# A change to a kernel

A Trainium2 kernel in raw Bass. Each change is traced through the code before it is run; then its result is given, and at the end why.

## The inputs

From the reference program:

~~~python
kernel_name = 'mk_adj_resnorm_d2_adj_r2_647bff'
_drawn_inputs = setup_inputs
def setup_inputs(seed: int=0):
    np.random.seed(seed)
    _w = jnp.asarray
    def _rec_inputs():
        import jax
        import jax.numpy as jnp
        _gk = jax.random.key(seed)
        x = -0.0002928 + 1 * jax.random.normal(jax.random.fold_in(_gk, 1), (2048, 512), jnp.float32)
        _w = (1.0 + jnp.arange(2048, dtype=jnp.float32)) ** (-0.5)
        _w = _w / _w.mean()
        _pij = jnp.clip(0.0078125 * _w[:, None] * _w[None, :], 0.0, 1.0)
        _a = jax.random.uniform(jax.random.fold_in(_gk, 2), (2048, 2048)) < _pij
        _af = _a.astype(jnp.float32)
        adj = _af
        return (x, adj)
    x, adj = _rec_inputs()
    def _L0_gnn_setup():
        import jax, jax.numpy as jnp
        import numpy as np
        N = 2048
        D_IN = 512
        H = 16
        DH = D_IN // H
        ALPHA = 0.2
        MASK_VAL = -65500.0
        key = jax.random.key(seed)
        ks = jax.random.split(key, 7)
        x = jax.random.normal(ks[0], (N, D_IN), dtype=jnp.float32)
        adj = jax.random.randint(ks[1], (N, N), 0, 2).astype(jnp.float32)
        s = 1.0 / np.sqrt(D_IN)
        W_seq = jax.random.normal(ks[2], (D_IN, D_IN), dtype=jnp.float32) * s
        a1 = jax.random.normal(ks[3], (DH,), dtype=jnp.float32) / np.sqrt(DH)
        a2 = jax.random.normal(ks[4], (DH,), dtype=jnp.float32) / np.sqrt(DH)
        W_out = jax.random.normal(ks[5], (D_IN, D_IN), dtype=jnp.float32) * s
        b_out = jax.random.normal(ks[6], (D_IN,), dtype=jnp.float32) * 0.01
        return {'x': x, 'adj': adj, 'W_seq': W_seq, 'a1': a1, 'a2': a2, 'W_out': W_out, 'b_out': b_out}
    _L0_gnn_all = _L0_gnn_setup()
    _L0_gnn_in = {k: v for k, v in _L0_gnn_all.items() if k in ('W_seq', 'a1', 'a2', 'W_out', 'b_out')}
    del _L0_gnn_all
    def _L1_gnn_setup():
        import jax, jax.numpy as jnp
        import numpy as np
        N = 4096
        D = 512
        def adjacent_mat(adj):
            adj = adj + jnp.eye(adj.shape[0], dtype=adj.dtype)
            deg = jnp.sum(adj, axis=1)
            dinv = jnp.where(deg > 0, deg ** (-0.5), 0.0).astype(adj.dtype)
            return dinv[:, None] * adj * dinv[None, :]
        key = jax.random.key(seed)
        k1, k2 = jax.random.split(key)
        x = jax.random.normal(k1, (N, D), dtype=jnp.float32)
        Coefficient2 = 1e-08 * jnp.ones((N, N), dtype=jnp.float32)
        A = jax.random.uniform(k2, (N, N), dtype=jnp.float32)
        return {'x': x, 'Coefficient2': Coefficient2, 'A': A}
    _L1_gnn_all = _L1_gnn_setup()
    _L1_gnn_in = {k: v for k, v in _L1_gnn_all.items() if k in ()}
    del _L1_gnn_all
    return {'x': x, 'adj': adj, 'L0_gnn_W_seq': _L0_gnn_in['W_seq'], 'L0_gnn_a1': _L0_gnn_in['a1'], 'L0_gnn_a2': _L0_gnn_in['a2'], 'L0_gnn_W_out': _L0_gnn_in['W_out'], 'L0_gnn_b_out': _L0_gnn_in['b_out']}
def setup_inputs(seed=0):
    import zlib
    import numpy as np
    out = dict(_drawn_inputs(seed))
    spreads = {}
    factors = {}
    for name, (base, spread) in spreads.items():
        noise = np.random.default_rng([zlib.crc32(name.encode()), seed]).standard_normal(out[name].shape)
        drawn = base * np.exp(spread * noise) if base else spread * noise
        out[name] = jnp.asarray(drawn.astype(out[name].dtype))
    for name, factor in factors.items():
        out[name] = (out[name] * factor).astype(out[name].dtype)
    return out
~~~

## The kernel

This version passes the check below. Parts that the changes do not touch are left out, as marked.

~~~python
import numpy as np
# ... lines 2 to 8 stand in the diff
    N, D = x.shape
    NT = N // P
    H = 16
    DH = D // H
    DV = DH + 1
    KC = D // P
    SLOPE = 0.2
    EPS = 1e-5
    BIG = 2.0 ** 60
    SPLIT = 2.0 ** 11
    UNSPLIT = 1.0 / SPLIT
    TOP = 2.0 ** 14
# ... lines 21 to 34 stand in the diff
        def sb(name, shape, dt):
            return ctx.enter_context(nc.sbuf_tensor(name, shape, dt))
        def sem(name):
            return ctx.enter_context(nc.semaphore(name))
        MT = sb("MT", [P, NT, N], bf16)
        SEQ = sb("SEQ", [P, NT, H, DV], f32)
        X1 = SEQ[:, :, :, :].rearrange("p t h d -> p t (h d)")
        RG = sb("RG", [P, 8192], f32)
        adj_f = RG[:, 0:2 * N].rearrange("p (u n) -> p u n", u=2)
        G = RG[:, :].bitcast(bf16).rearrange("p (s n) -> p s n", s=NG)
# ... lines 45 to 51 stand in the diff
        WS = RZ[:, 4096:6144].rearrange("p (k d) -> p k d", k=KC)
        xs = RZ[:, 6144:7168].rearrange("p (u d) -> p u d", u=2)
        xT = RZ[:, 7168:8192].rearrange("p (u d) -> p u d", u=2)
        WO = RZ[:, 4096:6144].rearrange("p (k d) -> p k d", k=KC)
        wk = RZ[:, 0:4096].rearrange("p (b u d) -> p b u d", b=4, u=2)
        hT, xr, vv, ee = wk[:, 0], wk[:, 1], wk[:, 2], wk[:, 3]
        wk2 = RZ[:, 6144:8192].rearrange("p (b u d) -> p b u d", b=2, u=2)
        rr, v2x = wk2[:, 0], wk2[:, 1]
        PNB = 2 * NT * 6 * DV
        RP = sb("RP", [P, 3 * NT * P], f32)
        assert PNB // 2 + NT * 5 * DV <= 3 * NT * P
        PN = RP[:, 0:PNB // 2].bitcast(f16).rearrange("p (u t c d) -> p u t c d", u=2, t=NT, c=6)
        o = PNB // 2
        T = RP[:, o:o + NT * 2 * DV].rearrange("p (t e d) -> p t e d", t=NT, e=2)
        o += NT * 2 * DV
        V2 = RP[:, o:o + NT * 2 * DV].rearrange("p (t e d) -> p t e d", t=NT, e=2)
        o += NT * 2 * DV
# ... lines 69 to 74 stand in the diff
        HC = W5[:, 2:4, :]
        s1T = W5[0:H, :, :].rearrange("p k d -> p (k d)")
        lw, yw = W5[:, 0:2, :], W5[:, 2:4, :]
        idf = sb("idf", [P, P], f32)
        idb = sb("idb", [P, P], bf16)
        id2 = sb("id2", [P, P], bf16)
        mone = sb("mone", [P, 1], f32)
        ones = sb("ones", [P, NT], bf16)
# ... lines 83 to 93 stand in the diff
        EMP = sb("EMP", [P, NT], f32)
        DINV = sb("DINV", [P, NT], f32)
        DSX = sb("DSX", [P, NT], f32)
        DSZ = sb("DSZ", [P, NT], f32)
        DSL = sb("DSL", [P, NT], f32)
        NEr = sb("NEr", [NT, P], bf16)
        RD = sb("RD", [P, NT], f32)
        AV = sb("AV", [P, 2, DH], f32)
        WA = sb("WA", [P, KC, 2 * H], f32)
        bst = sb("bst", [P, 2, 6], f32)
        mv = sb("mv", [P, 2, 2], f32)
        vps = sb("vps", [P, 2], f32)
        rstd = sb("rstd", [P, 2], f32)
        mhalf = sb("mhalf", [P, NT], f32)
        RMAX = bass.bass_isa.ReduceOp.max
        pb = [ctx.enter_context(nc.psum_tensor(f"bank{i}", [P, 512], f32)) for i in range(8)]
        consts = sem("consts")
        wseq_in = sem("wseq_in")
        a_in = sem("a_in")
        x_in = [sem(f"x_in{u}") for u in range(2)]
        adj_in = [sem(f"adj_in{u}") for u in range(2)]
        xT_ps = sem("xT_ps")
        xT_sb = sem("xT_sb")
# ... lines 117 to 119 left out
        seq_sb = sem("seq_sb")
        s_sb = sem("s_sb")
        adjb_done = sem("adjb_done")
        mask_done = sem("mask_done")
        col_ps = sem("col_ps")
        mtA_ps = sem("mtA_ps")
        mtB_ps = sem("mtB_ps")
        mtA_sb = sem("mtA_sb")
        mtB_sb = sem("mtB_sb")
# ... lines 129 to 135 stand in the diff
        s1T_sb = sem("s1T_sb")
        s1_stored = sem("s1_stored")
        texp_in = sem("texp_in")
        texp_out = sem("texp_out")
        tabs_done = sem("tabs_done")
# ... lines 141 to 148 left out
        pn_ready = sem("pn_ready")
        z_ready = sem("z_ready")
        g_ready = sem("g_ready")
        g_used = sem("g_used")
        lo_out = sem("lo_out")
        bank_free = sem("bank_free")
# ... lines 155 to 157 left out
        deg_done = sem("deg_done")
# ... lines 159 to 190 left out
        class Steps:
            def __init__(self, s):
                self.s, self.n, self.made = s, 0, 0
            def mark(self, ins):
                ins.then_inc(self.s, 1)
                self.n = self.n + 1
                self.made = self.made + 1
            def wait(self, eng):
                eng.wait_ge(self.s, self.n)
            def enter(self, i, start, per):
                self.base, self.start, self.per, self.made = self.n, start, per, 0
                self.n = i * per + (self.base - start * per)
            def leave(self, end):
                assert self.made == self.per
                self.n = self.base + (end - self.start) * self.per
        block = ctx.enter_context(nc.Block())
        DS = bass.ds
        def sums(b, n):
# ... lines 209 to 231 stand in the diff
            sp.dma_start(nonempty_row.rearrange("(t p) -> t p", p=P), NEr[:, :]).then_inc(ne_stored, 16)
            sp.wait_ge(s1_stored, 16)
# ... lines 234 to 249 stand in the diff
            sp.dma_start(BB, b_out.rearrange("(o d) -> o d", o=1).broadcast_to([P, D])).then_inc(bb_in, 16)
            def load_xr(t, u):
                sp.dma_start(xr[:, u, :], x[DS(t * P, P), :]).then_inc(xr_in[u], 16)
            def load_ap(t, u):
                sp.dma_start(APN[:, u, :, :],
                             adj.rearrange("(t p) i -> p t i", p=P)[:, :, DS(t * P, P)]).then_inc(ap_in[u], 16)
            sp.wait_ge(g_ready, H * NT)
            for u in range(2):
                load_xr(u, u)
            sp.wait_ge(g_used, H * NT + NG)
            sp.wait_ge(hid_done, H)
            for u in range(2):
                load_ap(u, u)
            with sp.Fori(1, NT // 2) as p:
                for u in range(2):
                    t = p * 2 + u
                    sp.wait_ge(var_done, t - 1)
                    load_xr(t, u)
            with sp.Fori(1, NT // 2) as p:
                for u in range(2):
                    t = p * 2 + u
                    sp.wait_ge(s2_done, t - 1)
                    load_ap(t, u)
            with sp.Fori(0, NT // 2) as p:
                for u in range(2):
                    t = p * 2 + u
                    sp.wait_ge(out_ready, t + 1)
                    sp.dma_start(out[DS(t * P, P), :], yw[:, u, :]).then_inc(out_st[u], 16)
            for u in range(2):
                sp.wait_ge(out_st[u], 16 * (NT // 2))
        @block.gpsimd
        def _(gp):
            own = Steps(pool)
            own.mark(gp.memset(idf[:, :], 0.0))
            own.mark(gp.memset(idb[:, :], 0.0))
            own.mark(gp.memset(id2[:, :], 0.0))
            own.mark(gp.memset(mone[:, :], -1.0))
# ... lines 287 to 299 stand in the diff
                if not first:
                    gp.wait_ge(g_used, h * NT + (NG - NT))
# ... lines 302 to 307 stand in the diff
                    gp.tensor_tensor(V2[:, :, e, :], seq_h, w, ALU.mult).then_inc(v2_ready, 1)
            def combine(h, first=False):
                gp.wait_ge(bank_free, h * NB + 2 * NB)
                for e, tab in enumerate((AA, BBT)):
                    w = tab[:, DS(h, 1), :].rearrange("p o t -> p (o t)").unsqueeze(2).broadcast_to([P, NT, DV])
                    own.mark(gp.tensor_tensor(T[:, :, e, :], T[:, :, e, :], w, ALU.mult))
                own.wait(gp)
                if not first:
                    gp.wait_ge(hid_done, h)
                gp.tensor_tensor(ND[:, :, :], T[:, :, 0, :], T[:, :, 1, :], ALU.add).then_inc(comb_ready, 1)
# ... lines 318 to 320 left out
            gp.wait_ge(deg_done, 1)
            gp.tensor_tensor(DINV[:, :], DINV[:, :], mhalf[:, :], ALU.pow).then_inc(pow_done, 1)
# ... lines 323 to 335 left out
            def rstd_of(t, u, ready, done):
                gp.wait_ge(ready, t + 1)
                gp.tensor_tensor(rstd[:, u:u + 1], vps[:, u:u + 1], mhalf[:, 0:1], ALU.pow).then_inc(done, 1)
            def x_minus_1(t, u):
                gp.wait_ge(xr_in[u], (t - u) * 8 + 16)
                gp.tensor_tensor(xr[:, u, :], xr[:, u, :], mone[:, :].broadcast_to([P, D]), ALU.add).then_inc(xm_done, 1)
# ... lines 342 to 346 left out
            own.wait(gp)
            own.mark(gp.tensor_tensor(S2P[:, 0, :, :], APN[:, 0, :, :], MT[:, :, 0:P], ALU.add))
            own.wait(gp)
            gp.tensor_tensor(S2P[:, 0, 0, :], S2P[:, 0, 0, :], id2[:, :], ALU.add).then_inc(s2_done, 1)
            rstd_of(0, 0, var_done, rstd_done)
            rstd_of(1, 1, var_done, rstd_done)
            with gp.Fori(1, NT // 2) as p:
                for u in range(2):
                    x_minus_1(p * 2 + u, u)
                    rstd_of(p * 2 + u, u, var_done, rstd_done)
            with gp.Fori(0, NT // 2) as p:
                for u in range(2):
                    rstd_of(p * 2 + u, u, var2_done, rstd2_done)
# ... lines 360 to 366 stand in the diff
                    last = tr(pb[u][:, k * P:(k + 1) * P], xs[:, u, k * P:(k + 1) * P], idf[:, :])
                last.then_inc(xT_ps, 1)
            def seq_product(t, u, bank_used=True, bank4_used=True, wa=False):
                pe.wait_ge(xT_sb, t + 1)
# ... lines 371 to 377 stand in the diff
                if bank4_used:
                    pe.wait_ge(s_sb, t)
                for k in range(KC):
                    last = mm(pb[4][:, 0:2 * H], xT[:, u, k * P:(k + 1) * P], WA[:, k, :], start=(k == 0), stop=(k == KC - 1))
                last.then_inc(s_ps, 1)
            def mask_tiles(t, u, banks_used=True):
                pe.wait_ge(adjb_done, t + 1)
                for j in range(NT):
                    last = mm(pb[7][:, j:j + 1], adj_b[:, u, j * P:(j + 1) * P], ones[:, 0:1], start=False, stop=True,
                              skip_group_check=True)
                last.then_inc(col_ps, 1)
                pe.wait_ge(mask_done, t + 1)
# ... lines 390 to 395 stand in the diff
                        last = tr(bk[:, jj * P:(jj + 1) * P], mask_b[:, u, j * P:(j + 1) * P], idb[:, :])
                    last.then_inc(ps, 1)
# ... lines 398 to 403 stand in the diff
            seq_product(1, 1, False)
            x_transpose(2, 0)
            mask_tiles(1, 1)
            with pe.Fori(1, NT // 2 - 1) as p:
                for u in range(2):
# ... lines 409 to 418 left out
            pe.wait_ge(seq_sb, NT)
            for t in range(NT):
                last = tr(pb[t // 4][0:H, (t % 4) * P:(t % 4 + 1) * P], S1[:, :, t], idf[:, :])
                if t % 4 == 3:
                    last.then_inc(s1T_ps, 1)
            tr(pb[4][0:NT, 0:P], EMP[:, :], idf[:, :]).then_inc(ne_ps, 1)
            pe.wait_ge(s1T_sb, KC)
            pe.wait_ge(ne_sb, 1)
# ... lines 427 to 450 stand in the diff
                for k in range(KC):
                    last = tr(pb[u][:, k * P:(k + 1) * P], HC[:, u, k * P:(k + 1) * P], idf[:, :])
                last.then_inc(hT_ps, 1)
            def out_product(t, u, bank_used=True):
                pe.wait_ge(hT_sb, t + 1)
                if bank_used:
                    pe.wait_ge(v_added, t - 1)
                for k in range(KC):
                    last = mm(pb[2 + u][:, :], hT[:, u, k * P:(k + 1) * P], WO[:, k, :], start=(k == 0), stop=(k == KC - 1))
                last.then_inc(o_ps, 1)
# ... lines 461 to 478 left out
            def product(t, u, free, free_at, ready, moving, done, each=None):
# ... lines 480 to 482 left out
                for j in range(NT):
                    if each is not None:
                        pe.wait_ge(each, j + 1)
                    for l in range(2):
                        last = mm(pb[4 + 2 * u + l][:, :], S2P[:, u, j, :], moving[:, l, j, :],
                                  start=(j == 0), stop=(j == NT - 1))
                last.then_inc(done, 1)
# ... lines 490 to 497 left out
            with pe.Fori(1, NT // 2) as p:
# ... lines 499 to 502 left out
        def _(sc):
            A = nc.scalar.activation
            def cast_adj(t, u, fresh=False):
                sc.wait_ge(adj_in[u], (t - u) * 8 + 16)
                if not fresh:
                    sc.wait_ge(col_ps, t - 1)
                    sc.wait_ge(mask_done, t - 1)
# ... lines 510 to 517 stand in the diff
            cast_adj(0, 0, True)
            cast_adj(1, 1, True)
            evacuate(0, 0)
            with sc.Fori(1, NT // 2) as p:
                for u in range(2):
                    cast_adj(p * 2 + u, u)
                    evacuate(p * 2 + (u - 1), 1 - u)
            evacuate(NT - 1, 1)
            for k in range(KC):
                sc.wait_ge(s1T_ps, k + 1)
                A(s1T[:, k * 512:(k + 1) * 512], pb[k][0:H, :], ACT.Copy, scale=-BIG).then_inc(s1T_sb, 1)
            sc.wait_ge(texp_in, 1)
            A(FF, EE, ACT.Exp, scale=SLOPE).then_inc(act, 1)
            A(AA, AA, ACT.Exp, scale=1.0 - SLOPE).then_inc(act, 1)
            A(BBT, BBT, ACT.Exp, scale=SLOPE - 1.0).then_inc(act, 1)
            sc.wait_ge(act, 3)
            A(EE, EE, ACT.Exp).then_inc(texp_out, 1)
            def low_sums(h, first=False):
                sc.wait_ge(g_used, h * NT + (NT + NG))
                if not first:
                    sc.wait_ge(comb_ready, h)
                for b in range(NB):
                    n = min(IB, NT - b * IB)
                    A(T[:, b * IB:b * IB + n, :, :], sums(b, n)[:, :, :, 1, :], ACT.Copy, scale=UNSPLIT).then_inc(lo_out, 1)
# ... lines 542 to 548 stand in the diff
                    if j in ACTZ:
                        n = ACTZ.index(j)
                        if n >= NZ:
                            sc.wait_ge(g_ready, h * NT + (ACTZ[n - NZ] + 1))
# ... lines 553 to 572 stand in the diff
                if not fresh:
                    sc.wait_ge(o_ps, t - 1)
                A(hT[:, u, :], pb[u][:, :], ACT.Copy).then_inc(hT_sb, 1)
            def copy_hid(t, u, fresh=False):
                if not fresh:
                    sc.wait_ge(hT_ps, t - 1)
                A(HC[:, u, :].rearrange("p (h d) -> p h d", d=DH),
                  SEQ[:, DS(t, 1), :, 0:DH].rearrange("p o h d -> p (o h) d"), ACT.Copy).then_inc(hc_done, 1)
            def elu_exp(t, u):
                sc.wait_ge(v_added, t + 1)
                A(ee[:, u, :], vv[:, u, :], ACT.Exp).then_inc(ex_done, 1)
            def high_x(t, u):
                sc.wait_ge(v2x_done, t + 1)
                A(XH[:, 0, DS(t, 1), :].rearrange("p o d -> p (o d)"), v2x[:, u, :], ACT.Copy, scale=UNSPLIT).then_inc(xh_done, 1)
            sc.wait_ge(g_ready, H * NT)
            sc.wait_ge(hid_done, H)
            sc.wait_ge(g_used, H * NT + NG)
            copy_hid(0, 0, True)
            copy_hid(1, 1, True)
            move_hT(0, 0, True)
            copy_hid(2, 0)
            move_hT(1, 1, True)
            def first_layer(t, u, n=None):
                if n is None or n < NT - 1:
# ... lines 597 to 612 stand in the diff
                if not fresh:
                    sc.wait_ge(yv_done, t - 1)
                A(lw[:, u, :], pb[5 + 2 * u][:, :], ACT.Copy, scale=DSL[:, DS(t, 1)]).then_inc(yl_done, 1)
            def high_z(t, u):
                sc.wait_ge(yv_done, t + 1)
                A(ZH[:, 0, DS(t, 1), :].rearrange("p o d -> p (o d)"), yw[:, u, :], ACT.Copy, scale=UNSPLIT).then_inc(zh_done, 1)
            sc.wait_ge(xl_done, NT)
# ... lines 620 to 622 left out
            with sc.Fori(1, NT // 2) as p:
# ... lines 624 to 626 left out
            def low_o(t, u, free, free_at):
                sc.wait_ge(o2_ps, t + 1)
                sc.wait_ge(free, free_at)
                A(lw[:, u, :], pb[5 + 2 * u][:, :], ACT.Copy, scale=UNSPLIT / ZS).then_inc(ol_done, 1)
            for u in range(2):
                low_o(u, u, yv_done, NT)
            with sc.Fori(1, NT // 2) as p:
                for u in range(2):
                    low_o(p * 2 + u, u, ov_done, p * 2 + (u - 1))
        @block.vector
        def _(ve):
            V = nc.vector
# ... lines 639 to 644 stand in the diff
                own.wait(ve)
# ... lines 646 to 655 stand in the diff
                own.mark(V.tensor_scalar(EMP[:, DS(t, 1)], RS[:, u:u + 1], 0.0, None, ALU.is_equal))
                V.tensor_copy(ROW[:, DS(t, 1)], RS[:, u:u + 1]).then_inc(row_done, 1)
                own.wait(ve)
                if not fresh:
                    ve.wait_ge(mtB_ps, t - 1)
                V.tensor_scalar(mask_b[:, u, :], adj_b[:, u, :], EMP[:, DS(t, 1)], None, ALU.max).then_inc(mask_done, 1)
                ve.wait_ge(s_ps, t + 1)
                V.tensor_copy(TAB[:, 0:2, :, DS(t, 1)].rearrange("p e h o -> p e (h o)"),
# ... lines 664 to 673 stand in the diff
            move_xT(0, 0, True)
# ... lines 675 to 690 stand in the diff
            ve.wait_ge(row_done, NT)
            own.mark(V.tensor_tensor(ROW[:, :], pb[7][:, 0:NT], ROW[:, :], ALU.add))
            own.wait(ve)
# ... lines 694 to 702 stand in the diff
            own.mark(V.tensor_scalar(BBT, AA, 0.0, None, ALU.max))
            own.wait(ve)
            own.mark(V.tensor_scalar(AA, AA, 0.0, None, ALU.min))
            own.wait(ve)
            V.tensor_scalar(S2, S2, BIG, None, ALU.mult).then_inc(texp_in, 1)
            own.mark(V.tensor_copy(SEQ[:, :, :, DH], VM[:, :].unsqueeze(1).broadcast_to([P, NT, H])))
            own.mark(V.reciprocal(RV[:, :], VM[:, :]))
            own.wait(ve)
            own.mark(V.tensor_scalar(RV[:, :], RV[:, :], TOP * SPLIT, None, ALU.mult))
            own.wait(ve)
            rvb = RV[:, :].unsqueeze(2).broadcast_to([P, H, NT])
            ve.wait_ge(texp_out, 1)
            own.mark(V.tensor_tensor(EE, EE, rvb, ALU.mult))
            own.mark(V.tensor_tensor(FF, FF, rvb, ALU.mult))
            own.wait(ve)
            V.memset(RD[:, :], 1.0).then_inc(tabs_done, 1)
            def low_operands(h, u):
# ... lines 720 to 722 left out
                own.wait(ve)
                V.tensor_scalar(PN[:, u, :, 2:4, :].rearrange("p t c d -> p t (c d)"),
                                PN[:, u, :, 4:6, :].rearrange("p t c d -> p t (c d)"), -1.0, None, ALU.mult).then_inc(pn_ready, 1)
            def high_sums(h):
                for b in range(NB):
                    n = min(IB, NT - b * IB)
                    ve.wait_ge(lo_out, h * NB + (b + 1))
                    V.tensor_tensor(T[:, b * IB:b * IB + n, :, :], sums(b, n)[:, :, :, 0, :], T[:, b * IB:b * IB + n, :, :],
                                    ALU.add).then_inc(bank_free, 1)
            def hidden_head(h):
                ve.wait_ge(comb_ready, h + 1)
                own.mark(V.reciprocal(RD[:, :], ND[:, :, DH]))
                own.wait(ve)
                V.scalar_tensor_tensor(SEQ[:, :, DS(h, 1), 0:DH].rearrange("p t o d -> p t (o d)"), ND[:, :, 0:DH],
                                       VM[:, DS(h, 1)], RD[:, :].unsqueeze(2).broadcast_to([P, NT, DH]),
                                       ALU.mult, ALU.mult).then_inc(hid_done, 1)
            def att_head(h, u, first=False, last=False):
                ve.wait_ge(s1b_in[u], (h - u) * 8 + 16)
                ve.wait_ge(kb_ready, h + 1)
                for j in range(NT):
                    s = (u * NT + j) % NG
                    ve.wait_ge(g_used, h * NT + (j + 1))
                    if j in ACTZ:
                        n = ACTZ.index(j)
                        ve.wait_ge(z_ready, h * NV + (n + 1))
                        V.tensor_tensor(G[:, s, :], Z[:, (u * NV + n) % NZ, :], MT[:, j, :], ALU.min).then_inc(g_ready, 1)
                    else:
                        V.scalar_tensor_tensor(G[:, s, :], S1B[:, u, :], KB[:, u, j:j + 1], MT[:, j, :],
                                               ALU.is_lt, ALU.mult).then_inc(g_ready, 1)
                    if j == AT_SUMS and not first:
                        high_sums(h - 1)
                    if j == AT_LOW and not last:
                        low_operands(h + 1, 1 - u)
                    if j == AT_HID and not first:
                        hidden_head(h - 1)
# ... lines 758 to 809 left out
            def first_layer(t, u, n=None):
                if n is None or n < NT:
                    add_bias(t, u)
                if n is None or 3 <= n:
                    low_x(t - 3, 1 - u)
                def before():
                    if n is None or 2 <= n < NT + 2:
                        normalise(t - 2, u)
                if n is None or 1 <= n <= NT:
                    elu_and_add(t - 1, 1 - u, before)
                else:
                    before()
# ... lines 822 to 874 left out
            def o_sum(t, u, between, fresh=False):
# ... lines 876 to 879 left out
                own.wait(ve)
                V.tensor_tensor(yw[:, u, :], yw[:, u, :], X1[:, DS(t, 1), 0:D].rearrange("p o d -> p (o d)"), ALU.add).then_inc(ov_done, 1)
                ve.wait_ge(ov_done, t + 1)
                norm_stats(yw[:, u, :], u, var2_done, between)
            def o_norm(t, u):
                ve.wait_ge(rstd2_done, t + 1)
                V.tensor_scalar(yw[:, u, :], yw[:, u, :], mv[:, u, 0:1], rstd[:, u:u + 1], ALU.subtract, ALU.mult).then_inc(out_ready, 1)
# ... lines 887 to 901 left out
def kernel(**inputs):
    import numpy as _np
    import concourse.bacc as _bacc
    from concourse import mybir as _mybir
    from concourse.bass_utils import run_bass_kernel_spmd as _run
    nc = _bacc.Bacc("TRN2", target_bir_lowering=False, num_devices=1)
    arrays, args = {}, []
    for name in _INS:
        a = _np.ascontiguousarray(inputs[name])
        arrays[f"in_{name}_dram"] = a
        args.append(nc.dram_tensor(f"in_{name}_dram", a.shape, _mybir.dt.from_np(a.dtype), kind="ExternalInput").ap())
    for i, (shape, dtype) in enumerate(_OUTS):
        dt = _mybir.dt.from_np(_np.dtype(dtype))
# ... lines 915 to 920 stand in the diff
~~~

## The check

Each version is built for the chip and then run in the instruction-level simulator with its race detector on. The run must end, and the outputs must be finite and agree with the reference within bounds. A version can fail by a data race, a semaphore race, a deadlock, NaN or inf, wrong values, a read of memory that it has not written, or a refusal by the build. The simulator fills memory that was never written with NaN and refuses most reads of bytes that still belong to an earlier tile.

## Change 1, to the kernel above

~~~diff
--- before.py
+++ after.py
@@ -2,7 +2,7 @@
 import concourse.bass as bass
 from concourse import mybir
 from contextlib import ExitStack
-def gat_then_normalised_adjacency(nc, x, adj, w_seq, a1, a2, w_out, b_out, out, s1_rows, nonempty_row):
+def gat_then_normalised_adjacency(nc, x, adj, w_seq, a1, a2, w_out, b_out, out, s1_rows, nonempty_row, xt_tiles):
     f32, bf16, f16 = mybir.dt.float32, mybir.dt.bfloat16, mybir.dt.float16
     ALU, ACT, AX = mybir.AluOpType, mybir.ActivationFunctionType, mybir.AxisListType
     P = 128
@@ -21,14 +21,19 @@
     XS = 2.0 ** 9
     ZS = 2.0 ** 4
     NG = 8
-    NZ = 4
+    NZ = 3
+    HP = 4
+    PAIRS = (H - HP) // 2
+    CP = 2 * DH
+    SEQ_AT = (4, 5, 7, 8, 10, 11, 13, 14)
     DIRECT = (3, 7, 11, 15)
     NV = NT - len(DIRECT)
     IB = 3
     NB = -(-NT // IB)
     HALF = NT // 2
+    assert len(SEQ_AT) == HALF
     ACTZ = [j for j in range(NT) if j not in DIRECT]
-    AT_SUMS, AT_HIGH, AT_LOW, AT_HID = 5, 8, 10, 13
+    AT_SEQ, AT_SUMS, AT_HIGH, AT_LOW, AT_HID = 4, 5, 8, 10, 13
     assert (2 * NV) % NZ == 0 and (2 * NT) % NG == 0
     ctx = ExitStack()
     with ctx:
@@ -45,7 +50,8 @@
         XH = RG[:, :].bitcast(f16).rearrange("p (l t d) -> p l t d", l=2, t=NT)
         RZ = sb("RZ", [P, 8192], f32)
         ZH = RZ[:, :].bitcast(f16).rearrange("p (l t d) -> p l t d", l=2, t=NT)
-        Z = RZ[:, 0:4096].bitcast(bf16).rearrange("p (s n) -> p s n", s=NZ)
+        Z = RZ[:, 0:NZ * N // 2].bitcast(bf16).rearrange("p (s n) -> p s n", s=NZ)
+        XT2 = RZ[:, NZ * N // 2:NZ * N // 2 + 2 * D].rearrange("p (u d) -> p u d", u=2)
         S1B = RZ[:, 4096:8192].rearrange("p (u n) -> p u n", u=2)
         adj_b = RZ[:, 0:2048].bitcast(bf16).rearrange("p (u n) -> p u n", u=2)
         mask_b = RZ[:, 2048:4096].bitcast(bf16).rearrange("p (u n) -> p u n", u=2)
@@ -69,6 +75,10 @@
         ND = RP[:, o:o + NT * DV].rearrange("p (t d) -> p t d", t=NT)
         APN = RP[:, 0:2 * NT * P].rearrange("p (u t i) -> p u t i", u=2, t=NT)
         S2P = RP[:, 2 * NT * P:3 * NT * P].bitcast(bf16).rearrange("p (u t i) -> p u t i", u=2, t=NT)
+        WP = sb("WP", [P, KC, CP], f32)
+        WSQ = RG[:, 4096:4096 + KC * D].rearrange("p (k d) -> p k d", k=KC)
+        XSQ = RG[:, 6144:6144 + D]
+        XNt = RG[:, 6144 + D:6144 + D + 2]
         W5 = sb("W5", [P, 4, D], f32)
         WAtmp = W5[:, :, :].rearrange("p k (h d) -> p (k h) d", d=DH)
         BB = W5[:, 0, :]
@@ -83,11 +93,15 @@
         NEB = sb("NEB", [P, N], bf16)
         TAB = sb("TAB", [P, 6, H, NT], f32)
         S1, S2, EE, FF, AA, BBT = (TAB[:, i] for i in range(6))
-        VMT = T[:, :, 0, 0:H]
+        XN = sb("XN", [P, NT], f32)
+        XM = sb("XM", [P, 2], f32)
         VM = sb("VM", [P, H], f32)
-        C2 = sb("C2", [P, H], f32)
+        RMX = sb("RMX", [P, H + 1], f32)
+        C2 = RMX[:, 0:H]
         RV = sb("RV", [P, H], f32)
-        red = sb("red", [P, 2, H], f32)
+        red = sb("red", [P, H + 1], f32)
+        onesf = sb("onesf", [P, P], f32)
+        half = sb("half", [P, H], f32)
         KB = sb("KB", [P, 2, NT], f32)
         RS = sb("RS", [P, 2], f32)
         ROW = sb("ROW", [P, NT], f32)
@@ -129,7 +143,16 @@
         dve = sem("dve_step")
         pool = sem("pool_step")
         act = sem("act_step")
-        vm_done = sem("vm_done")
+        wsq_done = sem("wsq_done")
+        wn_ps = sem("wn_ps")
+        wn_max = sem("wn_max")
+        wn_done = sem("wn_done")
+        xn_done = sem("xn_done")
+        xT_st = [sem(f"xT_st{u}") for u in range(2)]
+        xt2_in = [sem(f"xt2_in{u}") for u in range(2)]
+        wp_in = sem("wp_in")
+        seqp_ps = sem("seqp_ps")
+        seqp_sb = sem("seqp_sb")
         red_done = sem("red_done")
         allred = sem("allred")
         s1T_ps = sem("s1T_ps")
@@ -209,23 +232,31 @@
             return pb[b][:, 0:n * 4 * DV].rearrange("p (i e l d) -> p i e l d", i=n, e=2, l=2)
         @block.sync
         def _(sp):
+            def load_x(t, u):
+                sp.dma_start(xs[:, u, :], x[DS(t * P, P), :]).then_inc(x_in[u], 16)
+            load_x(0, 0)
             sp.dma_start(WS, w_seq.rearrange("(k p) d -> p k d", p=P)).then_inc(wseq_in, 16)
             for i, a in enumerate((a1, a2)):
                 sp.dma_start(AV[:, i, :], a.rearrange("(o d) -> o d", o=1).broadcast_to([P, DH])).then_inc(a_in, 16)
-            def load_x(t, u):
-                sp.dma_start(xs[:, u, :], x[DS(t * P, P), :]).then_inc(x_in[u], 16)
+            load_x(1, 1)
             def load_adj(t, u):
                 sp.dma_start(adj_f[:, u, :], adj[DS(t * P, P), :]).then_inc(adj_in[u], 16)
+            def store_xT(t, u):
+                sp.wait_ge(xT_sb, t + 1)
+                sp.dma_start(xt_tiles[:, DS(t, 1), :].rearrange("p o d -> p (o d)"), xT[:, u, :]).then_inc(xT_st[u], 16)
             for u in range(2):
-                load_x(u, u)
                 load_adj(u, u)
             with sp.Fori(1, NT // 2) as p:
                 for u in range(2):
                     t = p * 2 + u
+                    sp.wait_ge(xn_done, t - 1)
                     sp.wait_ge(xT_ps, t - 1)
                     load_x(t, u)
                     sp.wait_ge(adjb_done, t - 1)
                     load_adj(t, u)
+                    store_xT(t - 2, u)
+            for u in range(2):
+                store_xT(NT - 2 + u, u)
             sp.wait_ge(s1T_sb, KC)
             sp.dma_start(s1_rows[:, :], s1T).then_inc(s1_stored, 16)
             sp.wait_ge(ne_sb, 1)
@@ -234,16 +265,40 @@
             def load_s1(h, u):
                 sp.dma_start(S1B[:, u, :], s1_rows[DS(h, 1), :].broadcast_to([P, N])).then_inc(s1b_in[u], 16)
             sp.wait_ge(s_ps, NT)
+            sp.wait_ge(xn_done, NT)
+            for u in range(2):
+                sp.wait_ge(xT_st[u], 16 * (NT // 2))
             load_s1(0, 0)
             load_s1(1, 1)
             sp.wait_ge(ne_stored, 16)
             sp.dma_start(NEB[:, :], nonempty_row.rearrange("(o n) -> o n", o=1).broadcast_to([P, N])).then_inc(ne_in, 16)
-            with sp.Fori(1, H // 2) as p:
-                for u in range(2):
-                    h = p * 2 + u
-                    sp.wait_ge(z_ready, h * NV - NV)
-                    sp.wait_ge(g_ready, h * NT - NT)
-                    load_s1(h, u)
+            def next_s1(h, u):
+                sp.wait_ge(z_ready, h * NV - NV)
+                sp.wait_ge(g_ready, h * NT - NT)
+                load_s1(h, u)
+            def load_xt2(t):
+                sp.dma_start(XT2[:, t % 2, :], xt_tiles[:, t, :]).then_inc(xt2_in[t % 2], 16)
+            def load_wp(q):
+                sp.dma_start(WP[:, :, :], w_seq.rearrange("(k p) d -> p k d", p=P)[:, :, DS(q * CP, CP)]).then_inc(wp_in, 16)
+            sp.wait_ge(mtA_ps, NT)
+            sp.wait_ge(mtB_ps, NT)
+            load_wp(HP // 2)
+            for t in range(NT):
+                if t >= 2:
+                    sp.wait_ge(seqp_ps, t - 1)
+                load_xt2(t)
+                if t % HALF == HALF - 1:
+                    next_s1(2 + t // HALF, t // HALF)
+            with sp.Fori(1, PAIRS) as p:
+                sp.wait_ge(seqp_ps, p * NT)
+                load_wp(p + HP // 2)
+                for t in range(NT):
+                    sp.wait_ge(seqp_ps, p * NT + (t - 1))
+                    load_xt2(t)
+                    if t % HALF == HALF - 1:
+                        next_s1(p * 2 + (2 + t // HALF), t // HALF)
+            for h in range(2 * PAIRS + 2, H):
+                next_s1(h, h % 2)
             sp.wait_ge(z_ready, (H - 1) * NV)
             sp.wait_ge(g_ready, (H - 1) * NT)
             sp.dma_start(WO, w_out.rearrange("(k p) d -> p k d", p=P)).then_inc(wout_in, 16)
@@ -287,13 +342,18 @@
             gp.memset(ones[:, :], 1.0).then_inc(consts, 1)
             gp.memset(MT[:, 0, 0:P], 0.0).then_inc(consts, 1)
             gp.memset(mhalf[:, :], -0.5).then_inc(consts, 1)
+            own.mark(gp.memset(half[:, :], 0.5))
+            gp.memset(onesf[:, :], 1.0).then_inc(consts, 1)
             own.wait(gp)
             for m, one in ((idf, 1.0), (idb, 1.0), (id2, 2.0)):
                 gp.affine_select(out=m[:, :], in_=m[:, :], compare_op=ALU.not_equal, fill=one, base=0,
                                  pattern=[[-1, P]], channel_multiplier=1).then_inc(consts, 1)
+            gp.wait_ge(wn_max, 1)
+            gp.tensor_tensor(VM[:, :], VM[:, :], half[:, :], ALU.pow).then_inc(wn_done, 1)
             gp.wait_ge(red_done, 2)
-            gp.partition_all_reduce(VM[:, :], red[:, 0, :], P, RMAX).then_inc(allred, 1)
-            gp.partition_all_reduce(C2[:, :], red[:, 1, :], P, RMAX).then_inc(allred, 1)
+            own.mark(gp.partition_all_reduce(RMX[:, :], red[:, :], P, RMAX))
+            own.wait(gp)
+            gp.tensor_tensor(XM[:, 1:2], RMX[:, H:H + 1], half[:, 0:1], ALU.pow).then_inc(allred, 1)
             def prep(h, u, first=False):
                 if not (first and u == 0):
                     gp.wait_ge(pn_ready, h)
@@ -302,6 +362,7 @@
                     gp.wait_ge(z_ready, h * NV - NV)
                     gp.wait_ge(g_ready, h * NT - NT)
                 gp.tensor_copy(KB[:, u, :], S2[:, DS(h, 1), :].rearrange("p o t -> p (o t)")).then_inc(kb_ready, 1)
+                gp.wait_ge(seqp_sb, 2 if first else h - u)
                 seq_h = SEQ[:, :, DS(h, 1), :].rearrange("p t o d -> p t (o d)")
                 for e, tab in enumerate((EE, FF)):
                     w = tab[:, DS(h, 1), :].rearrange("p o t -> p (o t)").unsqueeze(2).broadcast_to([P, NT, DV])
@@ -360,7 +421,7 @@
         @block.tensor
         def _(pe):
             mm, tr = nc.tensor.matmul, nc.tensor.transpose
-            pe.wait_ge(consts, 6)
+            pe.wait_ge(consts, 7)
             def x_transpose(t, u):
                 pe.wait_ge(x_in[u], (t - u) * 8 + 16)
                 for k in range(KC):
@@ -371,7 +432,7 @@
                 if bank_used:
                     pe.wait_ge(seq_sb, t - 1)
                 for k in range(KC):
-                    last = mm(pb[2 + u][:, :], xT[:, u, k * P:(k + 1) * P], WS[:, k, :], start=(k == 0), stop=(k == KC - 1))
+                    last = mm(pb[2 + u][:, 0:HP * DH], xT[:, u, k * P:(k + 1) * P], WS[:, k, 0:HP * DH], start=(k == 0), stop=(k == KC - 1))
                 last.then_inc(seq_ps, 1)
                 if wa:
                     pe.wait_ge(wa_done, 1)
@@ -390,6 +451,8 @@
                 for half, (ps, evacuated, bank) in enumerate(((mtA_ps, mtA_sb, 5), (mtB_ps, mtB_sb, 6))):
                     if banks_used:
                         pe.wait_ge(evacuated, t)
+                    elif half:
+                        pe.wait_ge(wn_max, 1)
                     bk = pb[bank][:, :].bitcast(bf16)
                     for jj in range(HALF):
                         j = half * HALF + jj
@@ -398,6 +461,10 @@
             mm(pb[7][:, 0:NT], MT[:, 0, 0:P], ones[:, :], start=True, stop=True, skip_group_check=True)
             x_transpose(0, 0)
             pe.wait_ge(wseq_in, 16)
+            pe.wait_ge(wsq_done, 1)
+            for k in range(KC):
+                last = mm(pb[6][:, :], onesf[:, :], WSQ[:, k, :], start=(k == 0), stop=(k == KC - 1))
+            last.then_inc(wn_ps, 1)
             seq_product(0, 0, False, False, wa=True)
             x_transpose(1, 1)
             mask_tiles(0, 0, False)
@@ -427,24 +494,42 @@
             pe.wait_ge(mtA_sb, NT)
             pe.wait_ge(mtB_sb, NT)
             pe.sem_inc(g_used, NG)
-            with pe.Fori(0, H // 2) as p:
-                for u in range(2):
-                    h = p * 2 + u
-                    pe.wait_ge(pn_ready, h + 1)
-                    for j in range(NT):
-                        s = (u * NT + j) % NG
-                        pe.wait_ge(g_ready, h * NT + (j + 1))
-                        for i in range(NT):
-                            bank, c = i // IB, (i % IB) * 4 * DV
-                            if j == 0 and i % IB == 0:
-                                pe.wait_ge(bank_free, h * NB + (bank + 1))
-                            mm(pb[bank][:, c:c + 4 * DV], G[:, s, i * P:(i + 1) * P],
-                               PN[:, u, j, 0:4, :].rearrange("p c d -> p (c d)"),
-                               start=(j == 0 and i % IB == 0), stop=(j == NT - 1), skip_group_check=True)
-                            last = mm(pb[bank][:, c + 2 * DV:c + 4 * DV], MT[:, j, i * P:(i + 1) * P],
-                                      PN[:, u, j, 4:6, :].rearrange("p c d -> p (c d)"),
-                                      start=False, stop=(j == NT - 1), skip_group_check=True)
-                        last.then_inc(g_used, 1)
+            def seq_tile(p, u, n):
+                if n == 0:
+                    pe.wait_ge(seqp_sb, p * 2 + (1 + u))
+                    if u == 0:
+                        pe.wait_ge(wp_in, p * 16 + 16)
+                pe.wait_ge(xt2_in[n % 2], p * (8 * NT) + (16 * (HALF * u + n) // 2 - 8 * (n % 2) + 16))
+                for k in range(KC):
+                    last = mm(pb[6 + u][:, n * CP:(n + 1) * CP], XT2[:, n % 2, k * P:(k + 1) * P], WP[:, k, :],
+                              start=(k == 0), stop=(k == KC - 1))
+                last.then_inc(seqp_ps, 1)
+            def att_head(p, u, seq):
+                h = p * 2 + u
+                pe.wait_ge(pn_ready, h + 1)
+                for j in range(NT):
+                    s = (u * NT + j) % NG
+                    pe.wait_ge(g_ready, h * NT + (j + 1))
+                    for i in range(NT):
+                        bank, c = i // IB, (i % IB) * 4 * DV
+                        if j == 0 and i % IB == 0:
+                            pe.wait_ge(bank_free, h * NB + (bank + 1))
+                        mm(pb[bank][:, c:c + 4 * DV], G[:, s, i * P:(i + 1) * P],
+                           PN[:, u, j, 0:4, :].rearrange("p c d -> p (c d)"),
+                           start=(j == 0 and i % IB == 0), stop=(j == NT - 1), skip_group_check=True)
+                        last = mm(pb[bank][:, c + 2 * DV:c + 4 * DV], MT[:, j, i * P:(i + 1) * P],
+                                  PN[:, u, j, 4:6, :].rearrange("p c d -> p (c d)"),
+                                  start=False, stop=(j == NT - 1), skip_group_check=True)
+                    last.then_inc(g_used, 1)
+                    if seq and j in SEQ_AT:
+                        seq_tile(p, u, SEQ_AT.index(j))
+            pe.wait_ge(deg_done, 1)
+            with pe.Fori(0, PAIRS) as p:
+                for u in range(2):
+                    att_head(p, u, True)
+            with pe.Fori(PAIRS, H // 2) as p:
+                for u in range(2):
+                    att_head(p, u, False)
             pe.wait_ge(hid_done, H)
             pe.wait_ge(wout_in, 16)
             def hid_transpose(t, u):
@@ -510,8 +595,8 @@
                 A(adj_b[:, u, :], adj_f[:, u, :], ACT.Copy, accum_out=RS[:, u:u + 1]).then_inc(adjb_done, 1)
             def evacuate(t, u):
                 sc.wait_ge(seq_ps, t + 1)
-                A(SEQ[:, DS(t, 1), :, 0:DH].rearrange("p o h d -> p (o h) d"),
-                  pb[2 + u][:, :].rearrange("p (h d) -> p h d", d=DH), ACT.Copy).then_inc(seq_sb, 1)
+                A(SEQ[:, DS(t, 1), 0:HP, 0:DH].rearrange("p o h d -> p (o h) d"),
+                  pb[2 + u][:, 0:HP * DH].rearrange("p (h d) -> p h d", d=DH), ACT.Copy).then_inc(seq_sb, 1)
                 sc.wait_ge(mtA_ps, t + 1)
                 A(MT[:, 0:HALF, DS(t * P, P)],
                   pb[5][:, :].bitcast(bf16).rearrange("p (j i) -> p j i", i=P), ACT.Copy).then_inc(mtA_sb, 1)
@@ -542,7 +627,12 @@
             def high_operands(h, u):
                 sc.wait_ge(v2_ready, h * 2 + 2)
                 A(PN[:, u, :, 0:5:4, :], V2[:, :, :, :], ACT.Copy, scale=UNSPLIT).then_inc(hi_ready, 1)
-            def att_head(h, u, lows=2, first=False, last=False):
+            def move_seq(h, u):
+                v = 1 - u
+                sc.wait_ge(seqp_ps, h * HALF)
+                A(SEQ[:, v * HALF:(v + 1) * HALF, DS(h + (2 + u), 2), 0:DH],
+                  pb[6 + v][:, :].rearrange("p (t h d) -> p t h d", t=HALF, h=2), ACT.Copy).then_inc(seqp_sb, 1)
+            def att_head(h, u, lows=2, seq=True, first=False, last=False):
                 sc.wait_ge(s1b_in[u], (h - u) * 8 + 16)
                 sc.wait_ge(kb_ready, h + 1)
                 for j in range(NT):
@@ -553,20 +643,24 @@
                         elif not first:
                             sc.wait_ge(g_ready, h * NT + (ACTZ[n - NZ] + 1 - NT))
                         A(Z[:, (u * NV + n) % NZ, :], S1B[:, u, :], ACT.Relu, bias=KB[:, u, j:j + 1], scale=-1.0).then_inc(z_ready, 1)
+                    if j == AT_SEQ and seq:
+                        move_seq(h, u)
                     if j == AT_SUMS and lows:
                         low_sums(h - 1, first=(lows == 1))
                     if j == AT_HIGH and not last:
                         high_operands(h + 1, 1 - u)
             sc.wait_ge(mtA_ps, NT)
             sc.wait_ge(mtB_ps, NT)
+            sc.wait_ge(seq_sb, NT)
+            sc.sem_inc(seqp_sb, 2)
             high_operands(0, 0)
-            att_head(0, 0, lows=0, first=True)
+            att_head(0, 0, lows=0, seq=False, first=True)
             att_head(1, 1, lows=1)
-            with sc.Fori(1, H // 2 - 1) as p:
+            with sc.Fori(1, PAIRS) as p:
                 for u in range(2):
                     att_head(p * 2 + u, u)
-            att_head(H - 2, 0)
-            att_head(H - 1, 1, last=True)
+            for h in range(2 * PAIRS, H):
+                att_head(h, h % 2, seq=(h == 2 * PAIRS), last=(h == H - 1))
             low_sums(H - 1)
             def move_hT(t, u, fresh=False):
                 sc.wait_ge(hT_ps, t + 1)
@@ -597,16 +691,17 @@
                     move_hT(t + 1, 1 - u)
                 if n is None or n < NT - 2:
                     copy_hid(t + 2, u)
+                if n is None or n >= 3:
+                    high_x(t - 3, 1 - u)
                 if n is None or n < NT:
                     elu_exp(t, u)
-                if n is None or n >= 2:
-                    high_x(t - 2, u)
             elu_exp(0, 0)
-            first_layer(1, 1, 1)
-            with sc.Fori(1, NT // 2 - 1) as p:
+            for t in range(1, 4):
+                first_layer(t, t % 2, t)
+            with sc.Fori(2, NT // 2 - 1) as p:
                 for u in range(2):
                     first_layer(p * 2 + u, u)
-            for t in range(NT - 2, NT + 2):
+            for t in range(NT - 2, NT + 3):
                 first_layer(t, t % 2, t)
             def low_y(t, u, fresh=False):
                 sc.wait_ge(y_ps, t + 1)
@@ -639,6 +734,7 @@
             own = Steps(dve)
             ve.wait_ge(wseq_in, 16)
             ve.wait_ge(a_in, 32)
+            V.tensor_tensor(WSQ, WS, WS, ALU.mult).then_inc(wsq_done, 1)
             ws_v = WS.rearrange("p k (h d) -> p (k h) d", d=DH)
             for i in range(2):
                 own.mark(V.tensor_tensor(WAtmp, ws_v, AV[:, i, :].unsqueeze(1).broadcast_to([P, KC * H, DH]), ALU.mult))
@@ -646,10 +742,13 @@
                 own.mark(V.tensor_reduce(WA[:, :, i * H:(i + 1) * H], WAtmp, AX.X, ALU.add))
                 own.wait(ve)
             V.memset(KB[:, :, :], 0.0).then_inc(wa_done, 1)
+            ve.wait_ge(wn_ps, 1)
+            V.tensor_reduce(VM[:, :], pb[6][:, :].rearrange("p (h d) -> p h d", d=DH), AX.X, ALU.max).then_inc(wn_max, 1)
             def move_xT(t, u, fresh=False):
                 ve.wait_ge(xT_ps, t + 1)
                 if not fresh:
                     ve.wait_ge(s_ps, t - 1)
+                    ve.wait_ge(xT_st[u], (t - u) * 8)
                 V.tensor_copy(xT[:, u, :], pb[u][:, :]).then_inc(xT_sb, 1)
             def prologue_tile(t, u, fresh=False, more=True, more_fresh=False):
                 ve.wait_ge(adjb_done, t + 1)
@@ -664,10 +763,10 @@
                               pb[4][:, 0:2 * H].rearrange("p (e h) -> p e h", e=2)).then_inc(s_sb, 1)
                 if more:
                     move_xT(t + 1, 1 - u, more_fresh)
-                ve.wait_ge(seq_sb, t + 1)
-                V.tensor_reduce(VMT[:, DS(t, 1), :].rearrange("p o h -> p (o h)"),
-                                SEQ[:, DS(t, 1), :, 0:DH].rearrange("p o h d -> p (o h) d"), AX.X, ALU.max,
-                                apply_absolute_value=True).then_inc(vm_done, 1)
+                own.mark(V.tensor_tensor_reduce(out=XSQ, in0=xs[:, u, :], in1=xs[:, u, :], scale=1.0, scalar=0.0,
+                                                op0=ALU.mult, op1=ALU.add, accum_out=XNt[:, u:u + 1]))
+                own.wait(ve)
+                V.tensor_copy(XN[:, DS(t, 1)], XNt[:, u:u + 1]).then_inc(xn_done, 1)
                 ve.wait_ge(mtB_ps, t + 1)
                 V.tensor_copy(MT[:, HALF:NT, DS(t * P, P)],
                               pb[6][:, :].bitcast(bf16).rearrange("p (j i) -> p j i", i=P)).then_inc(mtB_sb, 1)
@@ -675,16 +774,16 @@
             prologue_tile(0, 0, fresh=True, more_fresh=True)
             prologue_tile(1, 1, fresh=True)
             with ve.Fori(1, NT // 2 - 1) as p:
-                own.enter(p, 1, 2)
+                own.enter(p, 1, 4)
                 for u in range(2):
                     prologue_tile(p * 2 + u, u)
                 own.leave(NT // 2 - 1)
             prologue_tile(NT - 2, 0)
             prologue_tile(NT - 1, 1, more=False)
-            ve.wait_ge(vm_done, NT)
-            V.tensor_reduce(red[:, 0, :], VMT.rearrange("p t h -> p h t"), AX.X, ALU.max).then_inc(red_done, 1)
+            ve.wait_ge(xn_done, NT)
+            V.tensor_reduce(red[:, H:H + 1], XN[:, :], AX.X, ALU.max).then_inc(red_done, 1)
             ve.wait_ge(s_sb, NT)
-            V.tensor_reduce(red[:, 1, :], S2, AX.X, ALU.max).then_inc(red_done, 1)
+            V.tensor_reduce(red[:, 0:H], S2, AX.X, ALU.max).then_inc(red_done, 1)
             ve.wait_ge(ne_ps, 1)
             V.tensor_scalar(NEr[:, :], pb[4][0:NT, 0:P], -1.0, 1.0, ALU.mult, ALU.add).then_inc(ne_sb, 1)
             ve.wait_ge(col_ps, NT)
@@ -694,9 +793,10 @@
             own.mark(V.tensor_scalar(ROW[:, :], ROW[:, :], 0.5, 1.0, ALU.mult, ALU.add))
             own.wait(ve)
             V.tensor_scalar(DINV[:, :], ROW[:, :], 1e-30, None, ALU.max).then_inc(deg_done, 1)
-            ve.wait_ge(allred, 2)
-            c2b = C2[:, :].unsqueeze(2).broadcast_to([P, H, NT])
-            own.mark(V.tensor_scalar(VM[:, :], VM[:, :], 1e-30, None, ALU.max))
+            ve.wait_ge(allred, 1)
+            ve.wait_ge(wn_done, 1)
+            c2b = C2.unsqueeze(2).broadcast_to([P, H, NT])
+            own.mark(V.tensor_scalar(VM[:, :], VM[:, :], XM[:, 1:2], 1e-30, ALU.mult, ALU.max))
             own.mark(V.tensor_tensor(EE, S2, c2b, ALU.subtract))
             own.mark(V.tensor_tensor(AA, S1, c2b, ALU.add))
             own.wait(ve)
@@ -915,6 +1015,7 @@
         args.append(nc.dram_tensor(f"out_{i}_dram", shape, dt, kind="ExternalOutput").ap())
     args.append(nc.dram_tensor("s1_rows_dram", (16, 2048), _mybir.dt.float32, kind="Internal").ap())
     args.append(nc.dram_tensor("nonempty_dram", (2048,), _mybir.dt.bfloat16, kind="Internal").ap())
+    args.append(nc.dram_tensor("xt_tiles_dram", (128, 16, 512), _mybir.dt.float32, kind="Internal").ap())
     gat_then_normalised_adjacency(nc, *args)
     r = _run(nc, [arrays], core_ids=[0])
     return r.results[0]["out_0_dram"]
~~~

### Trace

1. Hunks in order.
- Signature: `xt_tiles`, DRAM [128,16,512].
- Constants: `NZ` 4→3, `HP=4`, `PAIRS=6`, `CP=64`, `SEQ_AT`, `AT_SEQ=4`.
- Views: `Z` is RZ 0:3072, `XT2` is RZ 3072:4096, `WSQ`/`XSQ`/`XNt` lie in RG 4096:6658. New tensors `WP`, `XN`, `XM`, `RMX`, `onesf`, `half`; `red` is reshaped.
- Semaphores: wsq, wn, xn, xT_st, xt2_in, wp_in, seqp ones; `vm_done` goes.
- SP: stores xT, reloads it as XT2, loads WP per pair, reorders S1 loads.
- Pool: `half`, `onesf`, square roots, one all-reduce, a `seqp_sb` wait in `prep`.
- PE: norm matmul in bank 6, four heads in the prologue, `seq_tile` in banks 6 and 7.
- ACT: smaller `evacuate`, `move_seq`, `high_x` one tile later.
- DVE: WSQ, norm maximum, row norms, new VM bound.
- Host: one more Internal tensor.

2. Does SBUF still fit? Large ones in bytes: MT 65536, SEQ 33792, RG 32768, RZ 32768, RP 24576, W5 8192, NEB 4096, TAB 6144: 207872. idf, idb, id2, ones, mone: 1060. WP 1024, onesf 512. VM, RMX, RV, red, half: 328. KB, RS, ROW: 200. Five [P,NT] tensors 320, NEr 256, RD 64, AV 256, WA 512, bst/mv/vps/rstd/mhalf 144, XN and XM 72. The total is 212620. Rounding the odd ones to 32 bytes adds about 212, giving 212832. The Trainium skill's SBUF page leaves about 208 KiB, 212992, after the descriptor scratch. It fits, but narrowly.

3. Start-up. consts gets ones, MT, mhalf, onesf and three selects: 7, matching `pe.wait_ge(consts, 7)`. DVE writes WSQ and then waits `wn_ps`; PE needs only `consts`, `wseq_in`, x tile 0 and `wsq_done`, so no cycle. `onesf` by WSQ puts each column's squared norm on all partitions, [128,512], one bank. Bank 6 is next written in `mask_tiles(0, 0, False)`, where `elif half: pe.wait_ge(wn_max, 1)` holds it until DVE has read it. The name `half` there is local to that function. Pool's root of VM follows `wn_max`, and DVE waits `wn_done`; `half` was memset under `own.mark` and `own.wait`.

4. Is xs still guarded? DVE now reads it for the norms. SP at t waits `xn_done >= t-1`, so tile t-2 is finished before its slot is reloaded. For t=2 that is tile 0; DVE's tile 0 needs only x tile 1, loaded up front. DVE tile 1 calls `move_xT(2)`, waiting `xT_st[0] >= 16`; SP issues that store in iteration t=2 after `xn_done>=1` and `adjb_done>=1`, both met. At t=15, `xT_st[1] >= 112` is seven stores, tiles 1 to 13. No cycle forms.

5. XNt is rewritten two tiles later. Is the earlier copy's read ordered? `xn_done` for t gates load t+2, then `x_in`, PE's transpose, `xT_ps`, and `move_xT(t+2)`, which precedes that write. XSQ has its own mark and wait. Marks per tile are EMP and the reduce, two each, so `own.enter(p, 1, 4)` agrees with `leave`. WSQ and XSQ precede G: DVE itself has waited on `wn_ps` and `xn_done` NT.

6. S1B covers WS, xs and xT. Their readers: PE (`s_ps` NT), DVE norms and the earlier `WAtmp` products (`xn_done` NT), the stores (`xT_st` 128 each), and the WSQ read, which PE awaited through `wsq_done`. All stand before `load_s1`. XT2 covers mask_b's slot 1; SP waits `mtA_ps` and `mtB_ps` at NT, the last readers. The xT_st waits also order the DRAM stores before the reloads.

7. XT2 counts. Global tile T=8u+n. T=0: 16; T=1: 8-8+16=16; T=15: 120-8+16=128; each pair adds 128, eight loads per slot. p=5 starts at 640+16. Reload of a slot waits `p*NT + (t-1)` tiles, so tile t-2 is consumed. WP reload waits `seqp_ps >= p*16`; PE's `wp_in` is p*16+16. WP columns are (p+2)*64, heads 2p+4 and 2p+5.

8. Is there a deadlock between SP and PE? SP loads tile 7, then `next_s1(2,0)` waits g_ready 16 and z_ready 12. PE has all eight tiles of head 0, so head 0 drains. Tile 15 precedes `next_s1(3,1)`. Middle trip p=3: tile 7, then `next_s1(8,0)` needs g_ready 112, through head 6, whose tiles are loaded. Last trip supplies heads 12 and 13; the trailing range supplies 14 and 15.

9. seqp_sb starts at 2 and becomes 2+h after `move_seq(h)`. PE head g waits g+1, the move at g-1, which emptied the same bank: g=2 waits 3, bank 6, emptied by h=1 with v=0. ACT at h waits `seqp_ps >= 8h`, the tiles of head h-1; h=12 waits 96, the whole total of 6*16. Destinations: h=1 heads 4,5 tiles 0-7; h=2 heads 4,5 tiles 8-15; h=12 heads 14,15. Pool `prep(4)` waits 4, both halves; `prep(14)` waits 14, the last value. `prep(4)` already waits g_ready 48, later than ACT's j=4 of head 2, so nothing new closes a circle. ACT's j=4 needs PE through j=14 of head h-1, which needs from ACT the Z that it has issued, its move at h-2, and its j=5 and j=8 work of that earlier head.

10. PSUM. Attention uses NB=6 banks, 0 to 5. Eight tiles of 64 floats fill one bank. The PSUM page says a starting matmul clears bits, not data, so finished tiles survive. PE writes bank 7 while ACT reads bank 6. The degree read of bank 7 is guarded by `pe.wait_ge(deg_done, 1)`, the DVE read of bank 6 by `mtB_sb` NT. The final move reaches PE through `prep(14)` and `hid_done`.

11. NZ=3: 24%3=0. At n=0 the previous tenant is ACTZ[-3]=12, and slot n%3 agrees with n=9. Z's three slots end exactly at XT2.

12. Values. VM is now largest column norm times largest row norm, an upper bound by Cauchy-Schwarz, roughly 27 against seq maxima near 5. The same VM fills the denominator column and RV, so it cancels; high and low f16 parts lose under three bits of range. TOP 2^14 leaves room below f16's maximum. `red` order matches: S2 in 0:H, norms in H; C2 views RMX, and `allred` fires after the awaited reduce. `tensor_tensor_reduce` has two SBUF inputs in one quadrant; its builder rules are not stated by the Trainium skill.

13. `high_x(t-3, 1-u)`: t runs 1..3, 4..13, 14..18, so tiles 0..15 once each. DVE's `low_x(t-3)` is in its iteration t, after `normalise(t-3)` in t-1. ACT does `high_x` before `elu_exp(t)`, so DVE's `low_x(t-3)` is not held by `elu_exp(t)`. The bodies in lines 758 to 809 are left out.

14. No fault was found. The riskiest new access is the bank 6/7 product with its XT2 reload, closed by `pe.wait_ge(seqp_sb, p * 2 + (1 + u))` and SP's `seqp_ps` waits. Residual risk is the narrow SBUF margin and unseen waits. The forecast is a pass.

Verdict before the run: it passes the check (chance of passing: 84 in 100).

### Result

The version passed the check.

## Why change 1 passed

A near version deadlocked:

~~~text
DeadlockException: Deadlock detected!
simulate(): machine quiescent with 52 timeline(s) still parked — deadlock:
  core 0 I-166: parked on SemWait { wait: SyncWait { sync_type: semaphore, id: 134, ant_name: Some("seqp_ps"), wait_mode: sem_ge_imm, wait_value: Some(13), wait_reg: None }, receive_overhead_ns: 0 }
  core 0 I-2062: parked on SemWait { wait: SyncWait { sync_type: semaphore, id: 155, ant_name: Some("g_ready"), wait_mode: sem_ge_reg, wait_value: None, wait_reg: Some("PE_tmp_2059") }, receive_overhead_ns: 29 }
~~~

From that version to this one:

~~~diff
--- before.py
+++ after.py
@@ -79,4 +79,5 @@
         WSQ = RG[:, 4096:4096 + KC * D].rearrange("p (k d) -> p k d", k=KC)
         XSQ = RG[:, 6144:6144 + D]
+        XNt = RG[:, 6144 + D:6144 + D + 2]
         W5 = sb("W5", [P, 4, D], f32)
         WAtmp = W5[:, :, :].rearrange("p k (h d) -> p (k h) d", d=DH)
@@ -362,5 +363,5 @@
                     gp.wait_ge(g_ready, h * NT - NT)
                 gp.tensor_copy(KB[:, u, :], S2[:, DS(h, 1), :].rearrange("p o t -> p (o t)")).then_inc(kb_ready, 1)
-                gp.wait_ge(seqp_sb, h + (2 - u))
+                gp.wait_ge(seqp_sb, 2 if first else h - u)
                 seq_h = SEQ[:, :, DS(h, 1), :].rearrange("p t o d -> p t (o d)")
                 for e, tab in enumerate((EE, FF)):
@@ -763,6 +764,8 @@
                 if more:
                     move_xT(t + 1, 1 - u, more_fresh)
-                V.tensor_tensor_reduce(out=XSQ, in0=xs[:, u, :], in1=xs[:, u, :], scale=1.0, scalar=0.0,
-                                       op0=ALU.mult, op1=ALU.add, accum_out=XN[:, DS(t, 1)]).then_inc(xn_done, 1)
+                own.mark(V.tensor_tensor_reduce(out=XSQ, in0=xs[:, u, :], in1=xs[:, u, :], scale=1.0, scalar=0.0,
+                                                op0=ALU.mult, op1=ALU.add, accum_out=XNt[:, u:u + 1]))
+                own.wait(ve)
+                V.tensor_copy(XN[:, DS(t, 1)], XNt[:, u:u + 1]).then_inc(xn_done, 1)
                 ve.wait_ge(mtB_ps, t + 1)
                 V.tensor_copy(MT[:, HALF:NT, DS(t * P, P)],
@@ -772,5 +775,5 @@
             prologue_tile(1, 1, fresh=True)
             with ve.Fori(1, NT // 2 - 1) as p:
-                own.enter(p, 1, 2)
+                own.enter(p, 1, 4)
                 for u in range(2):
                     prologue_tile(p * 2 + u, u)
~~~

The easiest place to break is the wait that `prep` gained on `seqp_sb`. In its head h-1, ACT reaches `if j == AT_HIGH and not last:` and runs `high_operands(h + 1, 1 - u)`. That call waits on `v2_ready`, which comes from Pool's `prep` of the next head. So `prep(h)` must not need a move that ACT makes in head h.

The count starts at 2 and each `move_seq` adds 1. `gp.wait_ge(seqp_sb, 2 if first else h - u)` asks even h for moves 1 to h-2. That covers its data, for example `prep(4)` with moves 1 and 2.

The near version asked `h + (2 - u)`. For `prep(2)` that is 4, so it needs `move_seq(2)`, which follows ACT's head 1. ACT stands at j=8 of head 1 on `v2_ready` 6. Z for j=9 is never written, so DVE gives no `g_ready` 26.

PE has finished j=8, having done 8+4=12 tiles. SP at t=14 is parked on `seqp_ps` 13, as the message prints. The parked `g_ready` wait with a PE register is likely PE's wait for j=9.

The rule is that a semaphore wait must be met by work that does not itself depend on what the waiter does after that wait. It follows from the code, and the message confirms it.

On a chip. No chip run of this version is shown, and a pass in the simulator leaves that open.

The trace in hindsight. The forecast was right. Step 9 decided it: it recounts the moves, 4 for `prep(4)` and 14 for `prep(14)`. It does not spell out the edge that matters, ACT's `high_operands` at j=8 waiting for the next head's `prep`; it mentions only "j=5 and j=8 work".

Step 4 has false words: "DVE's tile 0 needs only x tile 1". Tile 0 also waits `adjb_done` 1 and `s_ps` 1, among others; the adjacency load is issued up front too, so the conclusion stands.

The result settles that SBUF fits and the builder's acceptance of `tensor_tensor_reduce`. Step 13 rested partly on left-out lines, 758 to 809, which the pass covers in the simulator.

To carry over. When a helper that runs one head ahead gains a wait on a count made by another engine, list what that engine must receive from the helper before it makes that increment, and recount the first head that is not covered by the initial value.
